# A change to a kernel

A Trainium2 kernel in Tile for eight cores. Each change is traced through the code before it is run; then its result is given, and at the end why.

## The inputs

From the reference program:

~~~python
kernel_name = 'mk_flamingo_gated_d1_seqx_r4_ea3924'
~~~

The reference program's inputs, by name, type and shape, before any split over the cores:

~~~text
x: bfloat16 [4, 512, 256]
ctx_1024: bfloat16 [4, 512, 256]
g_xattn: bfloat16 [1]
g_ffn: bfloat16 [1]
L0_xattn_Wq: bfloat16 [16, 256, 16]
L0_xattn_bq: bfloat16 [16, 16]
L0_xattn_Wk: bfloat16 [16, 256, 16]
L0_xattn_bk: bfloat16 [16, 16]
L0_xattn_Wv: bfloat16 [16, 256, 16]
L0_xattn_bv: bfloat16 [16, 16]
L0_xattn_Wo: bfloat16 [256, 256]
L0_xattn_bo: bfloat16 [256]
L0_ffn_gate_kernel: bfloat16 [256, 8]
L0_ffn_w0_kernel: bfloat16 [8, 256, 512]
L0_ffn_w1_kernel: bfloat16 [8, 256, 512]
L0_ffn_wo_kernel: bfloat16 [8, 512, 256]
~~~

## The kernel

This version passes the check below.

~~~python
import random
from concourse import mybir
from concourse import masks
A = mybir.ActivationFunctionType
OP = mybir.AluOpType
BF = mybir.dt.bfloat16
F32 = mybir.dt.float32
I32 = mybir.dt.int32
U32 = mybir.dt.uint32
ET = mybir.EngineType
NE, C = 8, 64
def input_shard_spec():
    return {
        "x": (("core_a", "core_b"), "hbm", None),
        "ctx_1024": (("core_a", "core_b"), None, None),
    }
class Bank:
    def __init__(self, cls):
        self.cls, self.users, self.t, self.tag = cls, 0, None, None
class Op:
    pass
class Sched:
    HOP = {"PE": 0.19, "ACT": 0.17, "DVE": 0.15, "POOL": 0.10}
    TICK = 3.41333
    BLOCK, FIRST, REFILL, AHEAD = 256, 188, 3.65, 5
    WIDTH = {"C": 32, "D": 64, "N": 128}
    def __init__(self, arrivals, free, banks):
        self.ops, self.writers, self.arr, self.start, self.tags = [], {}, arrivals, dict(free), banks
        self.bias = 0.0
    def op(self, eng, cost, fn, r="", w="", ps=(), cols=0, mode="N", n=0):
        o = Op()
        o.eng, o.cost, o.fn, o.ps, o.cols, o.bias, o.w, o.mode, o.mms = eng, cost, fn, ps, cols, self.bias, w, mode, n
        o.deps, o.arr, o.succ, o.soft, o.n = [], 0.0, [], [], len(self.ops)
        for k in r.split():
            if k in self.writers:
                o.deps += self.writers[k]
            else:
                o.arr = max(o.arr, self.arr[k])
        o.deps = list(dict.fromkeys(o.deps))
        for d in o.deps:
            d.succ.append(o)
        for k in w.split():
            self.writers.setdefault(k, []).append(o)
        for b in ps:
            b.users += 1
        self.ops.append(o)
        return o
    def hop(self, a, b):
        if a.eng == b.eng:
            return 0.0 if a.eng in ("PE", "ACT") else 0.125
        return self.HOP[a.eng]
    def state(self, rng, old=None):
        if old is None:
            return [rng.gauss(0, 0.5) for _ in self.ops], rng.choice((0.0, 0.2, 0.4)), [rng.random() < 0.5 for _ in self.ops], rng.choice((0, 64, 128))
        d, keep, wide, slack = list(old[0]), old[1], list(old[2]), old[3]
        a, b, p = rng.randrange(len(self.byt)), rng.choice((5, 20, 60, 400)), rng.choice((0.05, 0.2, 0.5))
        for i in range(max(0, a - b), min(len(d), a + b)):
            if rng.random() < p:
                d[self.byt[i]] += rng.gauss(0, 0.5)
            if rng.random() < 0.1:
                wide[self.byt[i]] ^= True
        if rng.random() < 0.1:
            keep, slack = rng.choice((0.0, 0.2, 0.4)), rng.choice((0, 64, 128))
        return d, keep, wide, slack
    def plan(self, state, filler):
        shift, keep, wide, slack = state
        ops, engs = self.ops, list(self.start)
        free, tagfree = dict(self.start), {t: 0.0 for t in self.tags}
        pri = [o.pri + d for o, d in zip(ops, shift)]
        left, ready = [len(o.deps) for o in ops], [o.arr for o in ops]
        users, tag = {}, {}
        for o in ops:
            for b in o.ps:
                users[b] = users.get(b, 0) + 1
        avail = {e: [o for o in ops if o.eng == e and not o.deps] for e in engs}
        cols, mode = {3: 4000.0}, "N"
        slot, seen, asked, block = self.FIRST - 140, self.FIRST, 0.0, 0.0
        out, done, end = [], 0, 0.0
        while done < len(ops):
            e = min(engs, key=free.get)
            t = free[e]
            if t > 90:
                return 99.0, out
            best, nxt, soon = None, 1e9, []
            for o in avail[e]:
                rt = ready[o.n]
                new = [b for b in o.ps if b not in tag]
                if new:
                    rt = max(rt, sorted(tagfree[g] for g in new[0].cls)[len(new) - 1])
                if rt <= t + 0.02:
                    rank = pri[o.n] + (keep if e == "PE" and (o.mode == mode or o.mode in "FW" and mode != "S") else 0.0)
                    if best is None or rank > top:
                        best, top = o, rank
                elif rt < 1e8:
                    nxt = min(nxt, rt)
                    if rt < t + 0.25:
                        soon.append((rt, o))
            k = int(t / self.TICK)
            if best is not None:
                hold = [rt for rt, o in soon if pri[o.n] > pri[best.n] + 0.3 and rt - t < 0.6 * best.cost]
                if hold:
                    free[e] = min(hold)
                    continue
            elif e == "PE" and filler[2] < t < filler[3] and nxt > t + 0.06 and cols.get(k, 0) < 3900:
                g = [g for g in filler[1] if tagfree[g] <= t]
                if g:
                    out.append((t, g[0]))
                    slot += 8
                    cols[k] = cols.get(k, 0) + 256
                    free[e] = t + (0.14 if cols.get(k - 1, 0) > 3200 else 0.22)
                    tagfree[g[0]] = t + 0.3
                    continue
            if best is None:
                free[e] = max(t + 0.01, min([free[q] for q in engs if q != e and free[q] > t] + [nxt, t + 0.5]))
                continue
            o = best
            avail[e].remove(o)
            cost, width = o.cost, None
            if e == "PE":
                m = o.mode
                if m in "FW":
                    fast = slot + 64 - (seen - self.BLOCK) > (t - block) * self.BLOCK / self.REFILL + slack
                    m = "N" if m == "W" and (fast or wide[o.n]) else mode if mode != "S" else "C"
                if m != mode:
                    cost += 0.11
                mode, width = m, self.WIDTH.get(m)
                n = 2 * o.mms * (128 // width if o.mode in "FW" else 1)
                slot += n
                while slot >= seen - self.AHEAD:
                    block = max(block + self.REFILL, t + cost * max(0.0, 1 - (slot - seen + self.AHEAD) / max(n, 1)))
                    asked, seen = seen, seen + self.BLOCK
                if asked and slot > asked:
                    over = block - (t + cost * (1 - min(1.0, (slot - asked) / max(n, 1))))
                    cost += max(0.0, over)
                    asked = 0.0
                if k > 3 and cols.get(k - 1, 0) < 3200:
                    cost *= 1.55
                m = int((t + cost) / self.TICK)
                cols[m] = cols.get(m, 0) + o.cols
            for b in o.ps:
                if b not in tag:
                    tag[b] = next(g for g in b.cls if tagfree[g] <= t + 0.02)
                    tagfree[tag[b]] = 1e9
            out.append((t, (o, [tag[b] for b in o.ps], width)))
            free[e] = t + cost
            end = max(end, t + cost)
            for b in o.ps:
                users[b] -= 1
                if not users[b]:
                    tagfree[tag[b]] = t + cost + self.HOP[e]
            for s in o.succ:
                ready[s.n] = max(ready[s.n], t + cost + self.hop(o, s))
                left[s.n] -= 1
                if not left[s.n]:
                    avail[s.eng].append(s)
            done += 1
        return end, out
    def run(self, filler, tries):
        for o in reversed(self.ops):
            o.pri = o.cost + max([s.pri + self.hop(o, s) for s in o.succ] + [s.pri + 0.3 for s in o.soft], default=0.0)
        for o in self.ops:
            o.pri += o.bias
        rng, best = random.Random(1), None
        for n in range(tries):
            s = self.state(rng, best[1] if best and n > tries // 6 else None)
            end, out = self.plan(s, filler)
            if not best or end <= best[0]:
                best = end, s, out
                self.byt = [x[0].n for _, x in sorted(((t, x) for t, x in out if not isinstance(x, str)), key=lambda q: (q[0], q[1][0].n))] if end < 99 else list(range(len(self.ops)))
        end, _, out = best
        for _, (t, x) in sorted(enumerate(out), key=lambda q: (q[1][0], q[0])):
            if isinstance(x, str):
                filler[0](x)
            else:
                o, tags, self.width = x
                o.start = t
                for b, g in zip(o.ps, tags):
                    b.tag = g
                o.fn()
        return end
class K:
    def __init__(self, tc, ins, outs):
        self.tc, self.nc, self.ins, self.outs = tc, tc.nc, ins, outs
    def run(self):
        tc = self.tc
        with tc.sbuf_pool(name="cst", bufs=1) as self.cp, tc.psum_pool(name="ps", bufs=1) as self.pp:
            with tc.manual_schedule(engines={ET.PE, ET.Activation, ET.DVE, ET.Pool, ET.SP}):
                self.body()
    def T(self, shape, dt, name):
        return self.cp.tile(shape, dt, name=name)
    def pt(self, b, shape, dt=F32):
        if b.t is None:
            b.t = self.pp.tile(shape, dt, name=b.tag, tag=b.tag, bufs=1)
        return b.t
    def body(self):
        arr = self.loads()
        self.consts()
        self.B = ("b0", "b1", "b2", "b3")
        self.SC = ("s0", "s1")
        self.S = Sched(arr, {"PE": 11.85, "ACT": 10.2, "DVE": 10.9, "POOL": 10.6}, self.B + self.SC)
        self.op = self.S.op
        self.soft = {}
        self.S.bias = 2.0
        self.front()
        self.gprep()
        self.S.bias = 0.0
        for g in range(16):
            self.S.bias = 2.0 if g < 2 else 0.0
            self.attn(g)
        for hf in range(2):
            self.S.bias = 0.0 if hf else 1.5
            self.chain(hf)
        self.S.bias = 0.0
        for hf in range(2):
            self.ffn(hf)
        self.S.run((self.dummy, self.B, 13.8, 36.0), 1600)
        self.verdict()
    def verdict(self):
        nc, fi = self.nc, self.T([1, 1], I32, "fi")
        nc.vector.tensor_reduce(fi[:], self.every[0][0:1, :, 256:258], mybir.AxisListType.XY, OP.max)
        rv = nc.values_load(fi[0:1, 0:1], min_val=0, max_val=1)
        X, Y = (self.pp.tile([128, 512], F32, name=b + "slow", tag=b, bufs=1) for b in self.B[:2])
        with self.tc.If(rv != 0, preferred_fallthrough_block=False):
            for hf in range(2):
                self.slow(hf, self.o[hf][:, 0:256], X, Y)
                self.send(hf, self.T([128, 8, 256], BF, f"again{hf}"), self.o[hf][:, 0:256])
    def dummy(self, tag):
        b = Bank(self.B)
        b.tag = tag
        self.mw(32, self.pt(b, [128, 256]), self.wm[:, 0:128], self.wm[:, 0:256])
    def loads(self):
        nc, ins, T = self.nc, self.ins, self.T
        self.tdum = T([128, 1], F32, "tdum")
        nc.scalar.activation(self.tdum[:], nc.const_aps.tensor(0.0, [128, 1], F32), A.Exp)
        clk, arr = [9.75, 9.55], {}
        def dma(key, us, out, in_):
            nc.sync.dma_start(out=out, in_=in_)
            clk[1] += 0.36
            clk[0] = max(clk[0], clk[1]) + us
            arr[key] = clk[0] + 0.9
        xv = ins["x"].rearrange("b (t p) d -> p (b t) d", p=128)
        self.x = [T([128, 256], BF, f"x{t}") for t in range(2)]
        dma("x0", 0.2, self.x[0][:], xv[:, 0])
        self.ctx = T([128, 4, 256], BF, "ctx")
        dma("ctx", 0.76, self.ctx[:], ins["ctx_1024"].rearrange("b (t p) d -> p (b t) d", p=128))
        self.wt = {}
        def wload(n, mt):
            for fc in range(2):
                t = self.wt[n, mt, fc] = T([128, 128], BF, f"{n}{mt}{fc}")
                dma(f"{n}{mt}", 0.45, t[:].rearrange("p (h d) -> p h d", d=16),
                    ins["L0_xattn_" + n][8 * mt:8 * mt + 8, fc * 128:fc * 128 + 128, :].rearrange("h p d -> p h d"))
        wload("Wk", 0)
        wload("Wq", 0)
        dma("x1", 0.2, self.x[1][:], xv[:, 1])
        wload("Wk", 1)
        wload("Wq", 1)
        self.bqk = T([128, 2, 2], BF, "bqk")
        self.bv, self.g, self.bo = T([128, 256], BF, "bv"), T([128, 2], BF, "g"), T([128, 256], BF, "bo")
        self.boc, self.gk = T([128, 2], BF, "boc"), T([128, 2, 8], BF, "gk")
        dma("g", 0.11, self.g[:, 0:1], ins["g_xattn"][:].partition_broadcast(128))
        dma("g", 0.11, self.g[:, 1:2], ins["g_ffn"][:].partition_broadcast(128))
        dma("gk", 0.11, self.gk[:], ins["L0_ffn_gate_kernel"].rearrange("(c p) e -> p c e", p=128))
        dma("bv", 0.18, self.bv[:], ins["L0_xattn_bv"].rearrange("h d -> (h d)").partition_broadcast(128))
        wload("Wv", 0)
        wload("Wv", 1)
        dma("boc", 0.11, self.boc[:], ins["L0_xattn_bo"].rearrange("(c p) -> p c", p=128))
        dma("bo", 0.18, self.bo[:], ins["L0_xattn_bo"][:].partition_broadcast(128))
        self.won = T([128, 2, 256], BF, "won")
        dma("won", 0.37, self.won[:], ins["L0_xattn_Wo"].rearrange("(t p) c -> p t c", p=128))
        self.w0, self.w1, self.wo = [], [], []
        for e in range(NE):
            for lst, n, c in ((self.w0, "w0", 2), (self.w1, "w1", 2), (self.wo, "wo", 4)):
                w = T([128, c, 1024 // c], BF, f"{n}_{e}")
                dma(f"{n}_{e}", 0.8, w[:], ins[f"L0_ffn_{n}_kernel"][e].rearrange("(c p) h -> p c h", p=128))
                lst.append(w)
        arr["bqk"] = 13.05
        return arr
    def consts(self):
        nc, T = self.nc, self.T
        for i, n in enumerate(("bk", "bq")):
            nc.gpsimd.dma_start(out=self.bqk[:, 1 - i], in_=self.ins["L0_xattn_" + n].rearrange("h d -> (h d)").rearrange("(m p) -> p m", p=128))
        self.wm = T([128, 512], BF, "wm")
        nc.vector.memset(self.wm[:], 0.0)
        self.idf = T([128, 128], F32, "idf")
        masks.make_identity(nc, self.idf[:])
        ip = T([128, 1], I32, "ip")
        nc.gpsimd.iota(ip[:], pattern=[[0, 1]], base=0, channel_multiplier=1)
        self.nhalf = T([128, 1], F32, "nhalf")
        nc.gpsimd.memset(self.nhalf[:], -0.5)
        self.idb = T([128, 128], BF, "idb")
        nc.vector.tensor_copy(self.idb[:], self.idf[:])
        self.ip, self.mpar = ip, T([128, 2], F32, "mpar")
        ps = self.pp.tile([128, 2, 512], F32, name="s0", tag="s0", bufs=1)
        for i in range(6):
            nc.tensor.matmul(ps[:, i % 2], self.wm[:, 0:128], self.wm[:], start=True, stop=True)
    def mm(self, out, l, r, start=True, stop=True, **kw):
        self.nc.tensor.matmul(out, l, r, start=start, stop=stop, **kw)
    def tr(self, out, in_):
        self.nc.tensor.transpose(out, in_, self.idb[:])
    def mw(self, w, out, l, r, start=True, stop=True):
        w = w or self.S.width
        for c in range(0, 128, w):
            self.mm(out[c:c + w], l[:, c:c + w], r, start, stop, tile_position=(0, c))
    def tw(self, w, out, in_):
        self.mw(w, out, in_, self.idb[:])
    def front(self):
        nc, T, op, V = self.nc, self.T, self.op, self.nc.vector
        self.ctxT = T([128, 2, 512], BF, "ctxT")
        self.xn = [T([128, 256], BF, f"xn{t}") for t in range(2)]
        self.xnT = [T([128, 2, 128], BF, f"xnT{t}") for t in range(2)]
        self.KT = [T([128, 512], BF, f"KT{m}") for m in range(2)]
        self.QT = {(m, t): T([128, 2, 128], BF, f"QT{m}{t}") for m in range(2) for t in range(2)}
        self.bqkf = T([128, 2, 2], F32, "bqkf")
        self.V = T([128, 4, 16, 32], BF, "V")
        op("DVE", 0.07, lambda: V.tensor_copy(self.bqkf[:], self.bqk[:]), r="bqk", w="bqkf")
        ip = self.ip
        op("DVE", 0.07, lambda: V.tensor_scalar(ip[:], ip[:], 4, 1, OP.logical_shift_right, OP.bitwise_and), w="ip")
        op("DVE", 0.07, lambda: V.tensor_copy(self.mpar[:, 1:2], ip[:]), r="ip", w="mpar")
        op("DVE", 0.07, lambda: V.tensor_scalar(self.mpar[:, 0:1], ip[:], -1.0, 1.0, OP.mult, OP.add), r="ip", w="mpar")
        op("POOL", 1.1, lambda: nc.gpsimd.memset(self.V[:, :, :, 16:32], 1.0), w="V1")
        for t in range(2):
            self.ln(f"x{t}", self.x[t][:], self.xn[t][:], f"xn{t}")
            b = Bank(self.B)
            def f(t=t, b=b):
                ps = self.pt(b, [128, 2, 128], F32 if t else BF)
                for fc in range(2):
                    if t:
                        self.tw(0, ps[:, fc], self.xn[t][:, fc * 128:fc * 128 + 128])
                    else:
                        self.tr(ps[:, fc], self.xn[t][:, fc * 128:fc * 128 + 128])
            op("PE", 0.14, f, r=f"xn{t}", w=f"xtp{t}", ps=[b], cols=256, mode="F" if t else "N", n=2)
            op("DVE", 0.33 if t else 0.2, lambda t=t, b=b: V.tensor_copy(self.xnT[t][:], b.t[:]), r=f"xtp{t}", w=f"xnT{t}", ps=[b])
        for fc in range(2):
            b = Bank(self.B)
            def f(fc=fc, b=b):
                ps = self.pt(b, [128, 512], BF)
                for t in range(4):
                    self.tr(ps[:, t * 128:t * 128 + 128], self.ctx[:, t, fc * 128:fc * 128 + 128])
            op("PE", 0.43, f, r="ctx", w=f"ctp{fc}", ps=[b], cols=512, n=4)
            if fc == 0:
                op("ACT", 0.48, lambda b=b: nc.scalar.copy(self.ctxT[:, 0], b.t[:]), r="ctp0", w="ctxT", ps=[b])
            else:
                op("DVE", 0.33, lambda b=b: V.tensor_copy(self.ctxT[:, 1], b.t[:]), r="ctp1", w="ctxT", ps=[b])
        for mt in range(2):
            b = Bank(self.B)
            def f(mt=mt, b=b):
                ps = self.pt(b, [128, 512])
                for fc in range(2):
                    self.mw(0 if mt else 128, ps, self.wt["Wk", mt, fc], self.ctxT[:, fc], fc == 0, fc == 1)
            op("PE", 0.5, f, r=f"ctxT Wk{mt}", w=f"kp{mt}", ps=[b], cols=1024, mode="F" if mt else "N", n=2)
            bi = self.bqkf[:, 1, mt:mt + 1]
            for i in range(2):
                sl = slice(256 * i, 256 * i + 256)
                if mt == 0 and i == 0:
                    op("ACT", 0.36, lambda sl=sl, b=b, bi=bi: nc.scalar.activation(self.KT[0][:, sl], b.t[:, sl], A.Identity, bias=bi),
                       r="kp0 bqkf", w="KT0h0", ps=[b])
                else:
                    op("DVE", 0.39, lambda sl=sl, b=b, bi=bi, mt=mt: V.tensor_scalar(self.KT[mt][:, sl], b.t[:, sl], bi, None, OP.add),
                       r=f"kp{mt} bqkf", w=f"KT{mt}h{i}", ps=[b])
            for t in range(2):
                b = Bank(self.B)
                def f(mt=mt, t=t, b=b):
                    ps = self.pt(b, [128, 128])
                    for fc in range(2):
                        self.mw(0 if mt or t else 128, ps, self.wt["Wq", mt, fc], self.xnT[t][:, fc], fc == 0, fc == 1)
                op("PE", 0.14, f, r=f"xnT{t} Wq{mt}", w=f"qp{mt}{t}", ps=[b], cols=256, mode="F" if mt or t else "N", n=2)
                op("DVE", 0.42, lambda mt=mt, t=t, b=b: V.scalar_tensor_tensor(
                    self.QT[mt, t][:], b.t[:].unsqueeze(1).to_broadcast([128, 2, 128]), self.bqkf[:, 0, mt:mt + 1],
                    self.mpar[:].unsqueeze(2).to_broadcast([128, 2, 128]), OP.add, OP.mult), r=f"qp{mt}{t} bqkf mpar", w=f"QT{mt}{t}", ps=[b])
        bv3 = self.bv[:].rearrange("p (h d) -> p h d", d=16)
        for mt in range(2):
            for k2 in range(2):
                b = Bank(self.B)
                def f(mt=mt, k2=k2, b=b):
                    ps = self.pt(b, [128, 2, 8, 16])
                    for i in range(2):
                        kt = 2 * k2 + i
                        for fc in range(2):
                            self.mw(0, ps[:, i].rearrange("p h d -> p (h d)"), self.ctxT[:, fc, kt * 128:kt * 128 + 128], self.wt["Wv", mt, fc][:], fc == 0, fc == 1)
                op("PE", 0.27, f, r=f"ctxT Wv{mt}", w=f"vp{mt}{k2}", ps=[b], cols=512, mode="F", n=4)
                op("DVE", 0.335, lambda mt=mt, k2=k2, b=b: V.tensor_tensor(
                    self.V[:, 2 * k2:2 * k2 + 2, 8 * mt:8 * mt + 8, 0:16], b.t[:],
                    bv3[:, 8 * mt:8 * mt + 8].unsqueeze(1).to_broadcast([128, 2, 8, 16]), OP.add), r=f"vp{mt}{k2} bv", w=f"V{mt}", ps=[b])
    def ln(self, key, src, dst, out, ps=()):
        nc, T, op, V = self.nc, self.T, self.op, self.nc.vector
        st, mv, rs = T([128, 6], F32, "st" + out), T([128, 2], F32, "mv" + out), T([128, 1], F32, "rs" + out)
        def f():
            nc.gpsimd.tensor_scalar(rs[:], mv[:, 1:2], 1e-5, None, OP.add)
            nc.gpsimd.tensor_tensor(rs[:], rs[:], self.nhalf[:], OP.pow)
        g = src if callable(src) else (lambda: src)
        op("DVE", 0.335, lambda: V.bn_stats(st[:], g()), r=key, w=out + "s", ps=ps)
        op("DVE", 0.075, lambda: V.bn_aggr(mv[:], st[:]), r=out + "s", w=out + "m")
        op("POOL", 0.78, f, r=out + "m", w=out + "r")
        op("DVE", 0.26 if not ps else 0.34, lambda: V.tensor_scalar(dst, g(), mv[:, 0:1], rs[:], OP.subtract, OP.mult), r=f"{key} {out}m {out}r", w=out, ps=ps)
        return rs
    def gprep(self):
        nc, T, op, V = self.nc, self.T, self.op, self.nc.vector
        self.tg = T([128, 2], F32, "tg")
        op("ACT", 0.1, lambda: nc.scalar.activation(self.tg[:], self.g[:], A.Tanh), r="g", w="tg expset")
        self.om, self.ltri, self.io = T([128, 128], BF, "om"), T([128, 128], BF, "ltri"), T([128, 64], I32, "io")
        self.one1 = T([128, 128], BF, "one1")
        self.sl, self.o, self.every = None, [T([128, 258 - 2 * i], BF, f"o{i}") for i in range(2)], [T([128, 8, 258 - 2 * i], BF, f"every{i}") for i in range(2)]
        def f():
            nc.gpsimd.memset(self.om[:], 1.0 / 256)
            masks.make_upper_triangular(nc, self.ltri[:], val=1.0, diag=False)
            nc.gpsimd.iota(self.io[:], pattern=[[1, 64]], base=0, channel_multiplier=0)
            nc.gpsimd.memset(self.o[0][:, 256:258], 0.0)
            nc.gpsimd.memset(self.one1[:], 0.0)
            nc.gpsimd.memset(self.one1[0:1], 1.0)
        op("POOL", 1.0, f, w="om ltri io one1")
        b = Bank(self.B)
        def f():
            ps = self.pt(b, [128, 8])
            for fc in range(2):
                self.mw(0, ps, self.om, self.gk[:, fc], fc == 0, fc == 1)
        op("PE", 0.08, f, r="om gk", w="gps", ps=[b], mode="F", n=2)
        gc, self.ghl = T([128, 2, 8], F32, "gc"), T([128, 2, 2, 8], BF, "ghl")
        op("DVE", 0.085, lambda: V.tensor_tensor(gc[:], self.gk[:], b.t[:].unsqueeze(1).to_broadcast([128, 2, 8]), OP.subtract), r="gps gk", w="gc", ps=[b])
        op("DVE", 0.08, lambda: V.tensor_copy(self.ghl[:, 0], gc[:]), r="gc", w="gh")
        op("DVE", 0.085, lambda: V.tensor_tensor(self.ghl[:, 1], gc[:], self.ghl[:, 0], OP.subtract), r="gc gh", w="gl")
        self.tgbo, self.bob = T([128, 2], F32, "tgbo"), T([128, 2, 128], BF, "bob")
        op("DVE", 0.13, lambda: V.tensor_scalar(self.tgbo[:], self.boc[:], self.tg[:, 0:1], None, OP.mult), r="boc tg", w="tgbo")
        op("DVE", 0.2, lambda: V.tensor_copy(self.bob[:], self.tgbo[:].unsqueeze(2).to_broadcast([128, 2, 128])), r="tgbo", w="bob")
        self.xT = T([128, 2, 256], BF, "xT")
        bx = Bank(self.B)
        def f():
            ps = self.pt(bx, [128, 2, 256])
            for fc in range(2):
                for t in range(2):
                    self.tw(0, ps[:, fc, t * 128:t * 128 + 128], self.x[t][:, fc * 128:fc * 128 + 128])
        op("PE", 0.28, f, r="x0 x1", w="xTp", ps=[bx], cols=512, mode="F", n=4)
        op("DVE", 0.6, lambda: V.tensor_copy(self.xT[:], bx.t[:]), r="xTp", w="xT", ps=[bx])
        self.wg8 = T([128, 2, 8], BF, "wg8")
        bw = Bank(self.B)
        def f():
            ps = self.pt(bw, [128, 2, 8])
            for ct in range(2):
                for ot in range(2):
                    self.mw(0, ps[:, ct], self.won[:, ot, ct * 128:ct * 128 + 128], self.ghl[:, 0, ot], ot == 0, ot == 1)
        op("PE", 0.13, f, r="won gh", w="wgp", ps=[bw], mode="F", n=4)
        op("DVE", 0.14, lambda: V.tensor_scalar(self.wg8[:], bw.t[:], self.tg[:, 0:1], None, OP.mult), r="wgp tg", w="wg8", ps=[bw])
        self.iota8, self.iotac = T([128, 8], F32, "iota8"), T([128, C], BF, "iotac")
        op("DVE", 0.08, lambda: V.tensor_copy(self.iota8[:], self.io[:, 0:8]), r="io", w="iota8")
        op("DVE", 0.1, lambda: V.tensor_scalar(self.iotac[:], self.io[:], 1.0, None, OP.add), r="io", w="iotac")
        self.lx = T([128, 2, 8], F32, "lx")
        bl = Bank(self.B)
        def f():
            ps = self.pt(bl, [128, 2, 2, 8])
            for t in range(2):
                ops = [(l, fc) for fc in range(2) for l in (self.xT[:, fc, t * 128:t * 128 + 128], self.bob[:, fc])]
                for n, (l, fc) in enumerate(ops):
                    self.mw(0, ps[:, t], l, self.ghl[:, :, fc], n == 0, n == len(ops) - 1)
        op("PE", 0.25, f, r="xT gh gl bob", w="lxp", ps=[bl], mode="F", n=8)
        op("DVE", 0.09, lambda: V.tensor_reduce(self.lx[:], bl.t[:].rearrange("p t i e -> p t e i"), mybir.AxisListType.X, OP.add), r="lxp", w="lx", ps=[bl])
        self.woT, self.botg = T([128, 2, 256], BF, "woT"), T([128, 256], BF, "botg")
        bo = Bank(self.B)
        def f():
            ps = self.pt(bo, [128, 2, 256])
            for ct in range(2):
                for ot in range(2):
                    self.tw(0, ps[:, ct, ot * 128:ot * 128 + 128], self.won[:, ot, ct * 128:ct * 128 + 128])
        op("PE", 0.28, f, r="won", w="woTp", ps=[bo], cols=512, mode="F", n=4)
        op("DVE", 0.66, lambda: V.tensor_scalar(self.woT[:], bo.t[:], self.tg[:, 0:1], None, OP.mult), r="woTp tg", w="woT", ps=[bo])
        op("DVE", 0.26, lambda: V.tensor_scalar(self.botg[:], self.bo[:], self.tg[:, 0:1], None, OP.mult), r="bo tg", w="botg")
    def attn(self, g):
        nc, T, op = self.nc, self.T, self.op
        hf, mt, rp, kh = g // 8, (g // 4) % 2, (g // 2) % 2, g % 2
        if g == 0:
            self.pvb = {}
            self.pvs = [T([128, 4, 128], BF, f"pvs{t}") for t in range(2)]
        P = T([128, 2, 2, 2, 128], BF, f"P{g}")
        s = 2 * mt + rp
        b, pvb = Bank(self.SC), self.pvb.setdefault((hf, s), Bank(self.B))
        def f():
            sc = self.pt(b, [128, 2, 2, 2, 128])
            for kl in range(2):
                kt = 2 * kh + kl
                for j in range(2):
                    r = 2 * rp + j
                    self.mm(sc[:, j, kl], self.KT[mt][32 * r:32 * r + 32, kt * 128:kt * 128 + 128], self.QT[mt, hf][32 * r:32 * r + 32],
                            tile_position=(32 * r, 0))
        op("PE", 0.28, f, r=f"KT{mt}h{kh} QT{mt}{hf}" + (f" sc{g - 1}" if g else ""), w=f"sc{g}", ps=[b], cols=256, mode="S", n=4)
        op("ACT", 0.905, lambda: nc.scalar.activation(P[:], b.t[:], A.Exp, scale=0.25), r=f"sc{g} exp{g - 1}" if g else "sc0", w=f"exp{g} expset", ps=[b])
        def f():
            pv = self.pt(pvb, [128, 128])
            for kl in range(2):
                for c in range(4):
                    self.mm(pv[32 * c:32 * c + 32], self.V[:, 2 * kh + kl, 4 * s + c], P[:, c // 2, kl, c % 2],
                            kh == 0 and kl == 0, kh == 1 and kl == 1, tile_position=(0, 32 * c))
        op("PE", 0.14, f, r=f"exp{g} V{mt} V1" + (f" pv{g - 1}" if g % 8 else ""), w=f"pv{g}", ps=[pvb], cols=256, mode="C", n=8)
        if kh:
            op("DVE", 0.2, lambda: nc.vector.tensor_copy(self.pvs[hf][:, s], pvb.t[:]), r=f"pv{g}", w=f"pvs{hf}{s}", ps=[pvb])
    def chain(self, hf):
        nc, op, V = self.nc, self.op, self.nc.vector
        T = lambda shape, dt, name: self.T(shape, dt, f"{name}_{hf}")
        cls = self.B + self.SC if hf else self.B
        k = lambda s: " ".join(q + f"@{hf}" for q in s.split())
        w, md = 0, "F"
        rz, at, atT = T([128, 16], F32, "rz"), T([128, 16, 16], BF, "at"), T([128, 2, 128], BF, "atT")
        bq, bt = Bank(cls), Bank(cls)
        for n, ss in enumerate(((0, 1, 2), (3,))):
            h = slice(4 * ss[0], 4 * ss[-1] + 4)
            def f(ss=ss):
                pq = self.pt(bq, [128, 16, 32])
                for q in ss:
                    self.tw(w, pq[:, 4 * q:4 * q + 4].rearrange("p h d -> p (h d)"), self.pvs[hf][:, q])
            op("PE", 0.08 * len(ss), f, r=" ".join(f"pvs{hf}{q}" for q in ss), w=k(f"pq{n}"), ps=[bq], cols=128 * len(ss), mode=md, n=len(ss))
            op("DVE", 0.08 if n else 0.14, lambda h=h: V.reciprocal(rz[:, h], bq.t[:, h, 16]), r=k(f"pq{n}"), w=k(f"rz{n}"), ps=[bq])
            op("DVE", 0.14 if n else 0.27, lambda h=h: V.tensor_tensor(at[:, h], bq.t[:, h, 0:16], rz[:, h].unsqueeze(2).to_broadcast([128, h.stop - h.start, 16]), OP.mult),
               r=k(f"rz{n}"), w=k(f"at{n}"), ps=[bq])
        for ct in range(2):
            op("PE", 0.08, lambda ct=ct: self.tw(w, self.pt(bt, [128, 2, 128])[:, ct], at[:].rearrange("p h d -> p (h d)")[:, ct * 128:ct * 128 + 128]),
               r=k("at0 at1" if ct else "at0"), w=k(f"atp{ct}"), ps=[bt], cols=128, mode=md, n=1)
            eng = (nc.scalar.copy, "ACT", 0.16) if hf else (V.tensor_copy, "DVE", 0.2)
            op(eng[1], eng[2], lambda ct=ct, e=eng[0]: e(atT[:, ct], bt.t[:, ct]), r=k(f"atp{ct}"), w=k("atT"), ps=[bt])
        bl, bx = Bank(cls), Bank(cls)
        def f():
            lg = self.pt(bl, [128, 8])
            for ct in range(2):
                self.mw(w, lg, atT[:, ct], self.wg8[:, ct], ct == 0, ct == 1)
        op("PE", 0.05, f, r=k("atT") + " wg8", w=k("lg"), ps=[bl], mode=md, n=2)
        def f():
            x1p = self.pt(bx, [128, 256])
            self.mw(w, x1p, self.idb, self.x[hf][:], True, False)
            self.mw(w, x1p, self.one1, self.botg[:], False, False)
        op("PE", 0.27, f, r=k("at0") + f" x{hf} one1 botg", w=k("x1a"), ps=[bx], cols=512, mode=md, n=2)
        def f():
            for ct in range(2):
                self.mw(w, bx.t, atT[:, ct], self.woT[:, ct], False, ct == 1)
        op("PE", 0.27, f, r=k("x1a atT") + " woT", w=k("x1p"), ps=[bx], cols=512, mode=md, n=2)
        lgs, mx = T([128, 8], F32, "lgs"), T([128, 8], F32, "mx")
        e0, mk, rkm = T([128, 8], F32, "e0"), T([128, 8], BF, "mk"), T([128, 8], BF, "rkm")
        op("DVE", 0.08, lambda: V.tensor_tensor(lgs[:], bl.t[:], self.lx[:, hf], OP.add), r=k("lg") + " lx", w=k("lgs"), ps=[bl])
        op("DVE", 0.08, lambda: V.max(mx[:], lgs[:]), r=k("lgs"), w=k("mx"))
        op("DVE", 0.13, lambda: V.tensor_scalar(mk[:], lgs[:], mx[:, 1:2], None, OP.is_ge), r=k("lgs mx"), w=k("mk"))
        op("DVE", 0.13, lambda: V.tensor_scalar(e0[:], lgs[:], mx[:, 0:1], None, OP.is_equal), r=k("lgs mx"), w=k("e0"))
        br = Bank(cls)
        op("PE", 0.03, lambda: self.mw(w, self.pt(br, [128, 8]), self.ltri, mk[:]), r=k("mk") + " ltri", w=k("rk"), ps=[br], mode=md, n=1)
        op("DVE", 0.08, lambda: V.scalar_tensor_tensor(rkm[:], br.t[:], 1.0, mk[:], OP.add, OP.mult), r=k("rk mk"), w=k("rkm"), ps=[br])
        x2b, x1 = T([128, 256], BF, "x2b"), T([128, 256], F32, "x1")
        rs = self.ln(k("x1p"), lambda: bx.t[:], x2b[:], k("x2b"), ps=[bx])
        if hf:
            op("ACT", 0.27, lambda: nc.scalar.copy(x1[:], bx.t[:]), r=k("x1p x2b") + "s", w=k("x1"), ps=[bx])
        else:
            op("DVE", 0.33, lambda: V.tensor_copy(x1[:], bx.t[:]), r=k("x1p"), w=k("x1"), ps=[bx])
        S = [T([128, 4, C], BF, f"S{i}") for i in range(2)]
        xs = [T([128, 2, 4 * C], BF, f"xs{i}") for i in range(2)]
        for i in range(2):
            eng, cost, e = "DVE", 0.335, V
            op(eng, cost, lambda i=i, e=e: e.tensor_tensor(S[i][:], self.iotac[:].unsqueeze(1).to_broadcast([128, 4, C]),
                                                           rkm[:, 4 * i:4 * i + 4].unsqueeze(2).to_broadcast([128, 4, C]), OP.is_equal), r=k("rkm") + " iotac", w=k(f"S{i}"))
            bg = [Bank(cls), Bank(cls)] if hf else [Bank(cls)] * 2
            for fc in range(2):
                def f(i=i, fc=fc, bg=bg):
                    for c in (fc,) if hf else (0, 1):
                        self.mw(0, self.pt(bg[c], [128, 2, 4 * C])[:, c], x2b[:, c * 128:c * 128 + 128], S[i][:].rearrange("p e c -> p (e c)"))
                if hf or not fc:
                    op("PE", 0.14 * (2 - hf), f, r=k(f"x2b S{i}"), w=k(f"xp{i}{fc}" if hf else f"xp{i}0 xp{i}1"), ps=[bg[fc]], cols=256 * (2 - hf), mode=md, n=2 - hf)
                if hf and not fc:
                    op("ACT", 0.27, lambda i=i, fc=fc, bg=bg: nc.scalar.copy(xs[i][:, fc], bg[fc].t[:, fc]), r=k(f"xp{i}{fc}"), w=k(f"xs{i}"), ps=[bg[fc]])
                else:
                    op("DVE", 0.33, lambda i=i, fc=fc, bg=bg: V.tensor_copy(xs[i][:, fc], bg[fc].t[:, fc]), r=k(f"xp{i}{fc}"), w=k(f"xs{i}"), ps=[bg[fc]])
        df, hr, th, wab = T([128, 1], F32, "df"), T([128, 1], F32, "hr"), T([128, 1], F32, "th"), T([128, 1], F32, "wab")
        wb, wg, Sw, SwT = T([128, 8], F32, "wb"), T([128, 8], BF, "wg"), T([128, 8, C], BF, "Sw"), T([128, 4, 128], BF, "SwT")
        op("DVE", 0.07, lambda: V.tensor_tensor(df[:], mx[:, 0:1], mx[:, 1:2], OP.subtract), r=k("mx"), w=k("df"))
        op("DVE", 0.07, lambda: V.tensor_scalar(hr[:], rs[:], 0.5, None, OP.mult), r=k("x2b") + "r", w=k("hr"))
        op("ACT", 0.19, lambda: nc.scalar.activation(th[:], df[:], A.Tanh, scale=hr[:]), r=k("df hr"), w=k("th"))
        op("DVE", 0.07, lambda: V.tensor_scalar(wab[:], th[:], -0.5, 0.5, OP.mult, OP.add), r=k("th"), w=k("wb"))
        op("DVE", 0.13, lambda: V.tensor_scalar(wb[:], mk[:], wab[:], None, OP.mult), r=k("wb mk"), w=k("wbb"))
        op("DVE", 0.14, lambda: V.scalar_tensor_tensor(wg[:], e0[:], th[:], wb[:], OP.mult, OP.add), r=k("th wbb e0"), w=k("wg"))
        for i in range(2):
            op("POOL", 0.57, lambda i=i: nc.gpsimd.tensor_tensor(Sw[:, 4 * i:4 * i + 4], S[i][:], wg[:, 4 * i:4 * i + 4].unsqueeze(2).to_broadcast([128, 4, C]), OP.mult),
               r=k(f"wg S{i}"), w=k("Sw"))
        bs = Bank(cls)
        def f():
            ps = self.pt(bs, [128, 4, 128])
            for p in range(4):
                self.tw(0, ps[:, p], Sw[:, 2 * p:2 * p + 2].rearrange("t e c -> t (e c)"))
        op("PE", 0.28, f, r=k("Sw"), w=k("SwTp"), ps=[bs], cols=512, mode="F", n=4)
        op("ACT", 0.48, lambda: nc.scalar.copy(SwT[:], bs.t[:]), r=k("SwTp"), w=k("SwT"), ps=[bs])
        cl, fg, fs = T([128, 16], F32, "cl"), T([128, 32], BF, "fg"), T([1, 1], F32, "fs")
        op("DVE", 0.08, lambda: V.tensor_scalar(cl[:], rz[:], 1e-20, 1e20, OP.max, OP.min), r=k("rz0 rz1"), w=k("cl"))
        op("DVE", 0.08, lambda: V.tensor_tensor(fg[:, 0:16], cl[:], rz[:], OP.is_equal), r=k("cl"), w=k("fg"))
        op("DVE", 0.08, lambda: V.tensor_scalar(fg[:, 16:24], rkm[:], C + 0.5, None, OP.is_le), r=k("rkm"), w=k("fg"))
        op("DVE", 0.08, lambda: V.tensor_scalar(fg[:, 24:32], mk[:], -0.0625, None, OP.mult), r=k("mk"), w=k("fg"))
        bf = Bank(cls)
        op("PE", 0.05, lambda: self.mw(0, self.pt(bf, [128, 32]), self.om, fg[:]), r=k("fg") + " om", w=k("fgs"), ps=[bf], mode="F", n=1)
        op("DVE", 0.08, lambda: V.tensor_reduce(fs[:], bf.t[0:1, :], mybir.AxisListType.X, OP.add), r=k("fgs"), w=k("fs"), ps=[bf])
        op("DVE", 0.08, lambda: V.tensor_scalar(self.o[0][0:1, 256 + hf:257 + hf], fs[:], (24 * 128 - 16.03125) / 256, None, OP.is_lt), r=k("fs"), w=f"flag{hf}")
        if not hf:
            self.xs, self.x1, self.SwT = [], [], []
        self.xs.append(xs), self.x1.append(x1), self.SwT.append(SwT)
    def ffn(self, hf):
        nc, op, V = self.nc, self.op, self.nc.vector
        T = lambda shape, dt, name: self.T(shape, dt, f"{name}_{hf}")
        cls = self.B + self.SC if hf else self.B
        k = lambda s: " ".join(q + f"@{hf}" for q in s.split())
        xs, ysb, ht = self.xs[hf], T([128, 4, 256], BF, "ysb"), []
        nt = 2
        for e in range(NE):
            ab = Bank(cls + (self.SC if not hf and e > 1 else ()))
            if hf == 0 and e == nt:
                op("ACT", 1.4, lambda: nc.scalar.activation(self.tdum[:], self.tdum[:], A.Silu), r="expset", w="siluset")
            def f(e=e, ab=ab):
                ps = self.pt(ab, [128, 2, 4, C])
                for i, w in enumerate((self.w0[e], self.w1[e])):
                    for j in range(4):
                        for fc in range(2):
                            self.mw(0, ps[:, i, j], w[:, fc, j * 128:j * 128 + 128], xs[e // 4][:, fc, e % 4 * C:e % 4 * C + C], fc == 0, fc == 1)
            w = op("PE", 0.53, f, r=k(f"xs{e // 4}") + f" w0_{e} w1_{e}" + (" " + k(f"w01{e - 1}") if e else "") + (" sc15" if e > 1 else ""), w=k(f"w01{e}"), ps=[ab], cols=1024, mode="W", n=16)
            i = 8 * hf + e
            for q in self.soft.get(i, []):
                q.soft.append(w)
            self.soft.setdefault(i + 1, []).append(w)
            h = T([128, 4, C], BF, f"ht{e}")
            ht.append(h)
            th = T([128, 4, C], F32, f"tha{e}")
            if hf == 0 and e < nt:
                u = T([128, 4, C], F32, f"ua{e}")
                op("ACT", 0.265, lambda ab=ab, th=th: nc.scalar.activation(th[:], ab.t[:, 0], A.Tanh, scale=0.5), r=k(f"w01{e}"), w=k(f"th{e}") + " expset", ps=[ab])
                op("DVE", 0.335, lambda ab=ab, th=th, u=u: V.scalar_tensor_tensor(u[:], th[:], 1.0, ab.t[:, 0], OP.add, OP.mult), r=k(f"th{e}"), w=k(f"u{e}"), ps=[ab])
                op("DVE", 0.335, lambda ab=ab, u=u, h=h: V.scalar_tensor_tensor(h[:], u[:], 0.5, ab.t[:, 1], OP.mult, OP.mult), r=k(f"u{e}"), w=k(f"ht{e}"), ps=[ab])
            else:
                op("ACT", 0.265, lambda ab=ab, th=th: nc.scalar.activation(th[:], ab.t[:, 0], A.Silu), r=k(f"w01{e}") + " siluset", w=k(f"th{e}"), ps=[ab])
                op("DVE", 0.335, lambda ab=ab, th=th, h=h: V.tensor_tensor(h[:], th[:], ab.t[:, 1], OP.mult), r=k(f"th{e}"), w=k(f"ht{e}"), ps=[ab])
            if e % 2:
                p, b = e // 2, Bank(cls)
                def f(p=p, b=b):
                    py = self.pt(b, [128, 256])
                    for j in range(4):
                        for i in range(2):
                            self.mm(py[64 * i:64 * i + 64], ht[2 * p + i][:, j], self.wo[2 * p + i][:, j], j == 0, j == 3, tile_position=(0, 64 * i))
                q = op("PE", 0.53, f, r=k(f"ht{e - 1} ht{e}") + f" wo_{e - 1} wo_{e}", w=k(f"py{p}"), ps=[b], cols=1024, mode="D", n=8)
                self.soft.setdefault(8 * hf + 2 * p + 4, []).append(q)
                op("ACT", 0.265, lambda p=p, b=b: nc.scalar.copy(ysb[:, p], b.t[:]), r=k(f"py{p}"), w=k(f"ysb{p}"), ps=[b])
        b = Bank(cls)
        def f(ps):
            acc = self.pt(b, [128, 256])
            for p in ps:
                self.mw(0, acc, self.SwT[hf][:, p], ysb[:, p], p == 0, p == 3)
        op("PE", 0.4, lambda: f((0, 1, 2)), r=k("SwT ysb0 ysb1 ysb2"), w=k("acc0"), ps=[b], cols=768, mode="F", n=3)
        op("PE", 0.13, lambda: f((3,)), r=k("SwT ysb3 acc0"), w=k("acc"), ps=[b], cols=256, mode="F", n=1)
        o = self.o[hf][:, 0:256]
        op("DVE", 0.4, lambda: V.scalar_tensor_tensor(o, b.t[:], self.tg[:, 1:2], self.x1[hf][:], OP.mult, OP.add), r=k("acc x1"), w=k("o"), ps=[b])
        q = op("POOL", 0.3, lambda: self.send(hf, self.every[hf], self.o[hf][:]), r=k("o") + ("" if hf else " flag0 flag1"))
        self.soft.setdefault(8 * hf + 13, []).append(q)
    def slow(self, hf, o, X, Y):
        nc, V = self.nc, self.nc.vector
        if self.sl is None:
            t = lambda shape, dt, n: self.T(shape, dt, "slow_" + n)
            self.sl = (t([128, 512], BF, "P"), t([128, 512], BF, "PT"), t([128, 256], BF, "at"), t([128, 2, 128], BF, "atT"), t([128, 256], F32, "x1"),
                       t([128, 256], BF, "x2b"), t([128, 2, 128], BF, "x2T"), t([128, 512], F32, "th"), t([128, 512], BF, "ht"), t([128, 256], F32, "acc"),
                       [t([128, 8], F32, f"a{i}") for i in range(8)], t([128, 8], U32, "ix"), [t([128, 1], F32, f"s{i}") for i in range(8)], t([128, 6], F32, "st"))
        P, PT, at, atT, x1, x2b, x2T, th, ht, acc, a8, ix, s1, st = self.sl
        for h in range(16):
            mt, r, par = h // 8, h % 8 // 2, h % 2
            q = slice(32 * r, 32 * r + 32)
            self.mm(X[:], self.QT[mt, hf][q, par], self.KT[mt][q], tile_position=(32 * r, 0))
            V.max(a8[0][:], X[:])
            V.tensor_scalar(s1[0][:], a8[0][:, 0:1], -0.25, None, OP.mult)
            nc.scalar.activation(P[:], X[:], A.Exp, bias=s1[0][:], scale=0.25)
            for kt in range(4):
                self.mm(Y[:, kt * 128:kt * 128 + 128], P[:, kt * 128:kt * 128 + 128], self.idb[:])
            nc.scalar.copy(PT[:], Y[:])
            for kt in range(4):
                self.mm(X[:, 0:17], PT[:, kt * 128:kt * 128 + 128], self.V[:, kt, h, 0:17], kt == 0, kt == 3)
            V.reciprocal(s1[1][:], X[:, 16:17])
            V.tensor_scalar(at[:, 16 * h:16 * h + 16], X[:, 0:16], s1[1][:], None, OP.mult)
        for ct in range(2):
            self.mm(Y[:, ct * 128:ct * 128 + 128], at[:, ct * 128:ct * 128 + 128], self.idb[:])
        V.tensor_copy(atT[:].rearrange("p c t -> p (c t)"), Y[:, 0:256])
        for ct in range(2):
            self.mm(X[:, 0:8], atT[:, ct], self.wg8[:, ct], ct == 0, ct == 1)
        lgs, mx, ixf, e0, e1, wg = a8[1:7]
        V.tensor_tensor(lgs[:], X[:, 0:8], self.lx[:, hf], OP.add)
        x1p = Y[:, 0:256]
        self.mm(x1p, self.idb[:], self.x[hf][:], True, False)
        self.mm(x1p, self.one1[:], self.botg[:], False, False)
        for ct in range(2):
            self.mm(x1p, atT[:, ct], self.woT[:, ct], False, ct == 1)
        V.max(mx[:], lgs[:])
        V.max_index(ix[:], mx[:], lgs[:])
        V.tensor_copy(ixf[:], ix[:])
        V.tensor_scalar(e0[:], self.iota8[:], ixf[:, 0:1], None, OP.is_equal)
        V.tensor_scalar(e1[:], self.iota8[:], ixf[:, 1:2], None, OP.is_equal)
        V.bn_stats(st[:], x1p)
        V.bn_aggr(a8[7][:, 0:2], st[:])
        mean, rs, df, hr, t1 = a8[7][:, 0:1], s1[2], s1[3], s1[4], s1[5]
        V.tensor_scalar(rs[:], a8[7][:, 1:2], 1e-5, None, OP.add)
        nc.gpsimd.tensor_tensor(rs[:], rs[:], self.nhalf[:], OP.pow)
        V.tensor_copy(x1[:], x1p)
        V.tensor_scalar(x2b[:], x1p, mean, rs[:], OP.subtract, OP.mult)
        V.tensor_tensor(df[:], mx[:, 0:1], mx[:, 1:2], OP.subtract)
        V.tensor_scalar(hr[:], rs[:], 0.5, None, OP.mult)
        nc.scalar.activation(t1[:], df[:], A.Tanh, scale=hr[:])
        V.tensor_scalar(s1[6][:], t1[:], 0.5, 0.5, OP.mult, OP.add)
        V.tensor_scalar(s1[7][:], t1[:], -0.5, 0.5, OP.mult, OP.add)
        V.tensor_scalar(e1[:], e1[:], s1[7][:], None, OP.mult)
        V.scalar_tensor_tensor(wg[:], e0[:], s1[6][:], e1[:], OP.mult, OP.add)
        for fc in range(2):
            self.mm(X[:, fc * 128:fc * 128 + 128], x2b[:, fc * 128:fc * 128 + 128], self.idb[:])
        V.tensor_copy(x2T[:].rearrange("p c t -> p (c t)"), X[:, 0:256])
        V.memset(acc[:], 0.0)
        for e in range(NE):
            for D, w in ((X, self.w0[e]), (Y, self.w1[e])):
                for j in range(4):
                    for fc in range(2):
                        self.mm(D[:, j * 128:j * 128 + 128], w[:, fc, j * 128:j * 128 + 128], x2T[:, fc], fc == 0, fc == 1)
            nc.scalar.activation(th[:], X[:], A.Silu)
            V.tensor_tensor(ht[:], th[:], Y[:], OP.mult)
            for j in range(4):
                self.mm(X[:, 0:256], ht[:, j * 128:j * 128 + 128], self.wo[e][:, j], j == 0, j == 3)
            V.scalar_tensor_tensor(acc[:], X[:, 0:256], wg[:, e:e + 1], acc[:], OP.mult, OP.add)
        V.scalar_tensor_tensor(o, acc[:], self.tg[:, 1:2], x1[:], OP.mult, OP.add)
    def send(self, hf, every, o):
        nc, tc = self.nc, self.tc
        with tc.collective(replica_groups=[list(range(8))], shared_outs=[every[:]], sems=1) as cc:
            (recv,) = cc.sems
            cc.remote_dma_broadcast_einops(every[:], o, remote_sem=recv, repeat="R p f -> S p R f")
            cc.wait_inc(recv, 16, acquire=[every[:]])
        out = self.outs[0].rearrange("b (r t p) d -> t p (b r) d", r=2, t=2)
        nc.sync.dma_start(out=out[hf], in_=every[:, :, 0:256])
def kernel(tc, ins, outs):
    K(tc, ins, outs).run()
~~~

## The check

Each version is built for the chip and then run in the instruction-level simulator with its race detector on. The run must end, and the outputs must be finite and agree with the reference within bounds. A version can fail by a data race, a semaphore race, a deadlock, NaN or inf, wrong values, a read of memory that it has not written, or a refusal by the build. The simulator fills memory that was never written with NaN and refuses most reads of bytes that still belong to an earlier tile. Tile gives a tile its slot at its first write; tiles of one tag take their slots in the order in which the code first writes them, while other ready work may be reordered; a deadlock over slots is found when the kernel is built.

## Change 1, to the kernel above

~~~diff
--- before.py
+++ after.py
@@ -30,6 +30,7 @@
     def op(self, eng, cost, fn, r="", w="", ps=(), cols=0, mode="N", n=0):
         o = Op()
         o.eng, o.cost, o.fn, o.ps, o.cols, o.bias, o.w, o.mode, o.mms = eng, cost, fn, ps, cols, self.bias, w, mode, n
+        o.tail = 0.0
         o.deps, o.arr, o.succ, o.soft, o.n = [], 0.0, [], [], len(self.ops)
         for k in r.split():
             if k in self.writers:
@@ -143,7 +144,7 @@
                     tagfree[tag[b]] = 1e9
             out.append((t, (o, [tag[b] for b in o.ps], width)))
             free[e] = t + cost
-            end = max(end, t + cost)
+            end = max(end, t + cost + o.tail)
             for b in o.ps:
                 users[b] -= 1
                 if not users[b]:
@@ -213,7 +214,7 @@
         self.S.bias = 0.0
         for hf in range(2):
             self.ffn(hf)
-        self.S.run((self.dummy, self.B, 13.8, 36.0), 1600)
+        self.S.run((self.dummy, self.B, 13.8, 36.0), 1500)
         self.verdict()
     def verdict(self):
         nc, fi = self.nc, self.T([1, 1], I32, "fi")
@@ -464,32 +465,28 @@
         op("DVE", 0.26, lambda: V.tensor_scalar(self.botg[:], self.bo[:], self.tg[:, 0:1], None, OP.mult), r="bo tg", w="botg")
     def attn(self, g):
         nc, T, op = self.nc, self.T, self.op
-        hf, mt, rp, kh = g // 8, (g // 4) % 2, (g // 2) % 2, g % 2
+        hf, mt, kt = g // 8, (g // 4) % 2, g % 4
         if g == 0:
             self.pvb = {}
             self.pvs = [T([128, 4, 128], BF, f"pvs{t}") for t in range(2)]
-        P = T([128, 2, 2, 2, 128], BF, f"P{g}")
-        s = 2 * mt + rp
-        b, pvb = Bank(self.SC), self.pvb.setdefault((hf, s), Bank(self.B))
-        def f():
-            sc = self.pt(b, [128, 2, 2, 2, 128])
-            for kl in range(2):
-                kt = 2 * kh + kl
-                for j in range(2):
-                    r = 2 * rp + j
-                    self.mm(sc[:, j, kl], self.KT[mt][32 * r:32 * r + 32, kt * 128:kt * 128 + 128], self.QT[mt, hf][32 * r:32 * r + 32],
-                            tile_position=(32 * r, 0))
-        op("PE", 0.28, f, r=f"KT{mt}h{kh} QT{mt}{hf}" + (f" sc{g - 1}" if g else ""), w=f"sc{g}", ps=[b], cols=256, mode="S", n=4)
+        P = T([128, 4, 2, 128], BF, f"P{g}")
+        b, pvb = Bank(self.SC), [self.pvb.setdefault((hf, 2 * mt + rp), Bank(self.B)) for rp in range(2)]
+        def f():
+            sc = self.pt(b, [128, 4, 2, 128])
+            for r in (0, 2, 1, 3):
+                self.mm(sc[:, r], self.KT[mt][32 * r:32 * r + 32, kt * 128:kt * 128 + 128], self.QT[mt, hf][32 * r:32 * r + 32], tile_position=(32 * r, 0))
+        op("PE", 0.14, f, r=f"KT{mt}h{kt // 2} QT{mt}{hf}" + (f" sc{g - 1}" if g else ""), w=f"sc{g}", ps=[b], cols=256, mode="S", n=4)
         op("ACT", 0.905, lambda: nc.scalar.activation(P[:], b.t[:], A.Exp, scale=0.25), r=f"sc{g} exp{g - 1}" if g else "sc0", w=f"exp{g} expset", ps=[b])
         def f():
-            pv = self.pt(pvb, [128, 128])
-            for kl in range(2):
+            for rp in range(2):
+                pv = self.pt(pvb[rp], [128, 128])
                 for c in range(4):
-                    self.mm(pv[32 * c:32 * c + 32], self.V[:, 2 * kh + kl, 4 * s + c], P[:, c // 2, kl, c % 2],
-                            kh == 0 and kl == 0, kh == 1 and kl == 1, tile_position=(0, 32 * c))
-        op("PE", 0.14, f, r=f"exp{g} V{mt} V1" + (f" pv{g - 1}" if g % 8 else ""), w=f"pv{g}", ps=[pvb], cols=256, mode="C", n=8)
-        if kh:
-            op("DVE", 0.2, lambda: nc.vector.tensor_copy(self.pvs[hf][:, s], pvb.t[:]), r=f"pv{g}", w=f"pvs{hf}{s}", ps=[pvb])
+                    self.mm(pv[32 * c:32 * c + 32], self.V[:, kt, 8 * mt + 4 * rp + c], P[:, 2 * rp + c // 2, c % 2], kt == 0, kt == 3, tile_position=(0, 32 * c))
+        op("PE", 0.14, f, r=f"exp{g} V{mt} V1" + (f" pv{g - 1}" if g % 8 else ""), w=f"pv{g}", ps=pvb, cols=256, mode="C", n=8)
+        if kt == 3:
+            for rp in range(2):
+                s = 2 * mt + rp
+                op("DVE", 0.2, lambda s=s, rp=rp: nc.vector.tensor_copy(self.pvs[hf][:, s], pvb[rp].t[:]), r=f"pv{g}", w=f"pvs{hf}{s}", ps=[pvb[rp]])
     def chain(self, hf):
         nc, op, V = self.nc, self.op, self.nc.vector
         T = lambda shape, dt, name: self.T(shape, dt, f"{name}_{hf}")
@@ -643,6 +640,7 @@
         o = self.o[hf][:, 0:256]
         op("DVE", 0.4, lambda: V.scalar_tensor_tensor(o, b.t[:], self.tg[:, 1:2], self.x1[hf][:], OP.mult, OP.add), r=k("acc x1"), w=k("o"), ps=[b])
         q = op("POOL", 0.3, lambda: self.send(hf, self.every[hf], self.o[hf][:]), r=k("o") + ("" if hf else " flag0 flag1"))
+        q.tail = 0.0 if hf else 4.5
         self.soft.setdefault(8 * hf + 13, []).append(q)
     def slow(self, hf, o, X, Y):
         nc, V = self.nc, self.nc.vector
~~~

### Trace

1. The hunks in order.
   - `o.tail = 0.0` in `Sched.op`: a planner number only.
   - `end = max(end, t + cost + o.tail)`: the score of a plan. No buffer is touched.
   - `1600` becomes `1500`: the number of plans tried.
   - `attn`: g now decodes to `hf, mt, kt`. `P` and the score tile become `[128, 4, 2, 128]`, and four row tiles r write one score tile (tags s0/s1). `pvb` becomes a pair of banks (tags b0 to b3), with accumulation over kt 0..3. The two `pvs` copies come at `kt == 3`.
   - `ffn`: `q.tail = 0.0 if hf else 4.5` on the send op.

2. Planner hunks. Does every op have `tail` before `plan` reads it? `o.tail = 0.0` is set in the constructor path, and `self.ffn(hf)` overwrites it before `self.S.run`. With tail 4.5 on the hf=0 send, `end` may grow, but the failure test is `t > 90`, on the engine clock, and 99 stays far above a normal score. The seed logic compares `n > tries // 6`, now 250. This closes: only the choice among plans changes.

3. Indices of the new loop. g = 0: hf 0, mt 0, kt 0. g = 3: kt 3. g = 6: mt 1, kt 2. g = 15: hf 1, mt 1, kt 3. The keys lhs `self.KT[mt][32 * r:32 * r + 32, kt * 128:kt * 128 + 128]` covers 32 partitions and 128 keys, and kt 3 ends at column 512, the tile's width. The read key is `KT{mt}h{kt // 2}`. Half 0 covers columns 0..255, so kt 0 and 1, and half 1 covers kt 2 and 3. Each read has its writer.

4. Do the heads match? A row group r has 32 partitions, two heads of 16, split by `mpar` in the middle axis of QT. So `sc[:, r, par]` is head 8mt + 2r + par. The pv matmul reads `P[:, 2 * rp + c // 2, c % 2]`, head 8mt + 2(2rp + c//2) + c%2 = 8mt + 4rp + c. The V index is `8 * mt + 4 * rp + c`. For mt 1, rp 1, c 3 both give 15. The values agree, and the slot s = 2mt + rp is the one that `chain` expects in `pvs{hf}{q}`.

5. pv accumulation. For each (hf, mt), two banks, one per rp. In each, column tile c writes partitions 32c..32c+31, a quadrant of its own. `kt == 0` starts and `kt == 3` stops. The op order is forced by `pv{g - 1}` within an hf. Can a start in one quadrant clear another group's bits? The Trainium skill's PSUM page makes the zero region bank by written quadrant, so groups in four quadrants are independent. The two rp groups lie in different banks. All pv matmuls use the full K of 128, so different c are column tiles, which may share a bank. This closes.

6. Does holding two b banks through four trips starve the planner? `new[0].cls` with `[len(new) - 1]` requires two free tags, and the assignment marks the first 1e9 before it looks for the second. At pv8 the pair for (0, 1) can still be held, four in all, but pv7 needs no new bank and the two DVE copies follow, which free them. With one pair held, two banks remain. The hf=0 chain holds `bx` for long and uses `bq`, `bt`, `bl`, `br`, `bg`, `bs` and `bf` in short turns, so one of two suffices. 1500 randomised plans include such orders. No deadlock is shown. `users` in `plan` is counted per bank through `ps=pvb`, a list, and `ps=[pvb[rp]]`, so release is right.

7. Score tile placement. `[128, 4, 2, 128]` fp32 is 1024 values, 4 KiB, two banks. s0 and s1 take four banks and b0..b3 the other four, eight in total as before. `sc[:, r]` is 256 fp32, 1 KiB. So r = 0 takes bytes 0..1023 and r = 1 takes 1024..2047, both in the first bank, while r = 2 and r = 3 take the second. One matmul of 256 columns stays inside one bank, so the operand is legal.

8. What orders the four score matmuls? The loop is `for r in (0, 2, 1, 3)` with `tile_position=(32 * r, 0)`: four different row tiles of the array, K = 32. Issue: row tile 0 to bank A, row tile 2 to bank B, row tile 1 to bank A, row tile 3 to bank B. All four output to partitions 0..127, so every quadrant of a bank is shared by two row tiles. Nothing lies between the four calls but the loop, and no other engine reads the tile until the Exp op.

9. Do row tiles 0 and 1 overlap in time? The Trainium skill's TensorE page says matmuls on distinct row groups run concurrently, with starts about 4 ns apart; each streams 256 columns, about 107 ns warm. One matmul to bank B between them delays row tile 1 by a few nanoseconds, not by a whole stream. The alternating order (0, 2, 1, 3) therefore does not separate the two writers of bank A. The planner's new cost of 0.14 for four matmuls of 256 columns also counts on more than two running at a time.

10. Is this overlap permitted? The Trainium skill's PSUM page states that different row tiles may not access one PSUM bank at the same time and that software must synchronise them; measured, it raises a collision error at four or more columns per matmul. Disjoint columns do not help, since the conflict is by bank and quadrant. Tile gives two TensorE instructions queue order only, which does not cover row tiles, so no semaphore appears between r = 0 and r = 1.

11. Was the earlier form the same? It had `sc[:, j, kl]` with r = 2rp + j: j selected the bank, so bank A saw only row tile 2rp and bank B only 2rp + 1. The two kl trips on one bank used the same row tile. The new layout removes that one-row-tile-per-bank property.

12. Remaining places. The next write to the same s tag comes after the Exp read of the old tile, a wait on another engine. Each start in bank A clears bits of the sibling's columns, but nothing accumulates there, so the data is unaffected. `P` keeps 2 KiB per partition, so SBUF does not grow. The send op changes only in `tail`.

13. Weighing. Steps 2 to 7 find indices, accumulation, banks and planner consistent, so values would be right if the writes did not meet. Step 10 finds two row tiles writing one bank with nothing between them, in every score op from g = 0, on every schedule. The forecast is a PSUM bank conflict between unordered TensorE writes in the score tile. The remaining doubt is whether the detector treats queue order on TensorE as enough.

Verdict before the run: it fails with a data race (chance of passing: 20 in 100).

### Result

The version failed with a data race.

~~~text
concourse.bass_interp.WorkerRaceCondition: Worker process crashed during simulation: 1 (exit code 1), 2 (exit code 1), 3 (exit code 1), 4 (exit code 1), 5 (exit code 1), 6 (exit code 1), 7 (exit code 1), 8 (exit code 1)
Worker 1 raised bass_rust.PsumBankConflict: PSUM bank conflict (core 0): PE WRITE(s0_430) and the earlier PE WRITE(s0_430) both use PSUM bank 0, partitions 0-31, and nothing orders them: the earlier instruction is PE instruction #66 and engine PE is only synchronized with PE instructions through #56. PSUM collision: two Tensor Engine matmuls from different row tiles (stationary operands at SBUF partitions 0 and 32, tiling mode 32x128) write the same PSUM bank quadrant (partitions 0-127 and 0-127) without ordering. The PE array runs different row tiles of one tiling mode concurrently; on trn2 t [cut]
Prior Instruction I-431 :  PE Matmult wait:S[DVE_88]>=15 out=[dt.float32@s0_430_set:[[1024, 128], [1, 256]]] in=[dt.bfloat16@QT00_226_set:[[256, 32], [1, 256]], dt.bfloat16@KT0_224_set:[[512, 32], [1, 128]]] start_tensor_calc=True stop_tensor_calc=True tile_size=(32, 128) tile_position=(0, 0) ldweights=False  layer=timed_kernel
Current Instruction I-433 :  PE Matmult out=[dt.float32@s0_430_set+256:[[1024, 128], [1, 256]]] in=[dt.bfloat16@QT00_226_set+8192:[[256, 32], [1, 256]], dt.bfloat16@KT0_224_set+16384:[[512, 32], [1, 128]]] start_tensor_calc=True stop_tensor_calc=True tile_size=(32, 128) tile_position=(32, 0) ldweights=False  layer=timed_kernel
Prior Instruction Traceback:
File "kernel.py", line 722, in kernel
K(tc, ins, outs).run()
File "kernel.py", line 189, in run
self.body()
File "kernel.py", line 217, in body
self.S.run((self.dummy, self.B, 13.8, 36.0), 1500)
File "kernel.py", line 180, in r
~~~

## Trying a fix

Steps 8 to 10 hold. The pair is I-431, r = 0 at `tile_position=(0, 0)`, and I-433, r = 1 at (32, 0), offset +256, both in bank 0 of `s0_430`. PE is synchronised only through #56, before #66. The repair must give each bank one row tile; two 64-row tiles of 512 columns do.

~~~diff
--- before.py
+++ after.py
@@ -291,5 +291,5 @@
         self.idb = T([128, 128], BF, "idb")
         nc.vector.tensor_copy(self.idb[:], self.idf[:])
-        self.ip, self.mpar = ip, T([128, 2], F32, "mpar")
+        self.ip, self.mpar = ip, T([128, 4], F32, "mpar")
         ps = self.pp.tile([128, 2, 512], F32, name="s0", tag="s0", bufs=1)
         for i in range(6):
@@ -311,12 +311,12 @@
         self.xnT = [T([128, 2, 128], BF, f"xnT{t}") for t in range(2)]
         self.KT = [T([128, 512], BF, f"KT{m}") for m in range(2)]
-        self.QT = {(m, t): T([128, 2, 128], BF, f"QT{m}{t}") for m in range(2) for t in range(2)}
+        self.QT = {(m, t): T([128, 4, 128], BF, f"QT{m}{t}") for m in range(2) for t in range(2)}
         self.bqkf = T([128, 2, 2], F32, "bqkf")
         self.V = T([128, 4, 16, 32], BF, "V")
         op("DVE", 0.07, lambda: V.tensor_copy(self.bqkf[:], self.bqk[:]), r="bqk", w="bqkf")
         ip = self.ip
-        op("DVE", 0.07, lambda: V.tensor_scalar(ip[:], ip[:], 4, 1, OP.logical_shift_right, OP.bitwise_and), w="ip")
-        op("DVE", 0.07, lambda: V.tensor_copy(self.mpar[:, 1:2], ip[:]), r="ip", w="mpar")
-        op("DVE", 0.07, lambda: V.tensor_scalar(self.mpar[:, 0:1], ip[:], -1.0, 1.0, OP.mult, OP.add), r="ip", w="mpar")
+        op("DVE", 0.07, lambda: V.tensor_scalar(ip[:], ip[:], 4, 3, OP.logical_shift_right, OP.bitwise_and), w="ip")
+        for h in range(4):
+            op("DVE", 0.07, lambda h=h: V.tensor_scalar(self.mpar[:, h:h + 1], ip[:], float(h), None, OP.is_equal), r="ip", w="mpar")
         op("POOL", 1.1, lambda: nc.gpsimd.memset(self.V[:, :, :, 16:32], 1.0), w="V1")
         for t in range(2):
@@ -366,7 +366,7 @@
                         self.mw(0 if mt or t else 128, ps, self.wt["Wq", mt, fc], self.xnT[t][:, fc], fc == 0, fc == 1)
                 op("PE", 0.14, f, r=f"xnT{t} Wq{mt}", w=f"qp{mt}{t}", ps=[b], cols=256, mode="F" if mt or t else "N", n=2)
-                op("DVE", 0.42, lambda mt=mt, t=t, b=b: V.scalar_tensor_tensor(
-                    self.QT[mt, t][:], b.t[:].unsqueeze(1).to_broadcast([128, 2, 128]), self.bqkf[:, 0, mt:mt + 1],
-                    self.mpar[:].unsqueeze(2).to_broadcast([128, 2, 128]), OP.add, OP.mult), r=f"qp{mt}{t} bqkf mpar", w=f"QT{mt}{t}", ps=[b])
+                op("DVE", 0.68, lambda mt=mt, t=t, b=b: V.scalar_tensor_tensor(
+                    self.QT[mt, t][:], b.t[:].unsqueeze(1).to_broadcast([128, 4, 128]), self.bqkf[:, 0, mt:mt + 1],
+                    self.mpar[:].unsqueeze(2).to_broadcast([128, 4, 128]), OP.add, OP.mult), r=f"qp{mt}{t} bqkf mpar", w=f"QT{mt}{t}", ps=[b])
         bv3 = self.bv[:].rearrange("p (h d) -> p h d", d=16)
         for mt in range(2):
@@ -470,11 +470,11 @@
             self.pvb = {}
             self.pvs = [T([128, 4, 128], BF, f"pvs{t}") for t in range(2)]
-        P = T([128, 4, 2, 128], BF, f"P{g}")
+        P = T([128, 8, 128], BF, f"P{g}")
         b, pvb = Bank(self.SC), [self.pvb.setdefault((hf, 2 * mt + rp), Bank(self.B)) for rp in range(2)]
         def f():
-            sc = self.pt(b, [128, 4, 2, 128])
-            for r in (0, 2, 1, 3):
-                self.mm(sc[:, r], self.KT[mt][32 * r:32 * r + 32, kt * 128:kt * 128 + 128], self.QT[mt, hf][32 * r:32 * r + 32], tile_position=(32 * r, 0))
-        op("PE", 0.14, f, r=f"KT{mt}h{kt // 2} QT{mt}{hf}" + (f" sc{g - 1}" if g else ""), w=f"sc{g}", ps=[b], cols=256, mode="S", n=4)
+            sc = self.pt(b, [128, 8, 128])
+            for i in range(2):
+                self.mm(sc[:, 4 * i:4 * i + 4], self.KT[mt][64 * i:64 * i + 64, kt * 128:kt * 128 + 128], self.QT[mt, hf][64 * i:64 * i + 64], tile_position=(64 * i, 0))
+        op("PE", 0.22, f, r=f"KT{mt}h{kt // 2} QT{mt}{hf}" + (f" sc{g - 1}" if g else ""), w=f"sc{g}", ps=[b], cols=512, mode="S", n=2)
         op("ACT", 0.905, lambda: nc.scalar.activation(P[:], b.t[:], A.Exp, scale=0.25), r=f"sc{g} exp{g - 1}" if g else "sc0", w=f"exp{g} expset", ps=[b])
         def f():
@@ -482,5 +482,5 @@
                 pv = self.pt(pvb[rp], [128, 128])
                 for c in range(4):
-                    self.mm(pv[32 * c:32 * c + 32], self.V[:, kt, 8 * mt + 4 * rp + c], P[:, 2 * rp + c // 2, c % 2], kt == 0, kt == 3, tile_position=(0, 32 * c))
+                    self.mm(pv[32 * c:32 * c + 32], self.V[:, kt, 8 * mt + 4 * rp + c], P[:, 4 * rp + c], kt == 0, kt == 3, tile_position=(0, 32 * c))
         op("PE", 0.14, f, r=f"exp{g} V{mt} V1" + (f" pv{g - 1}" if g % 8 else ""), w=f"pv{g}", ps=pvb, cols=256, mode="C", n=8)
         if kt == 3:
@@ -652,5 +652,5 @@
         P, PT, at, atT, x1, x2b, x2T, th, ht, acc, a8, ix, s1, st = self.sl
         for h in range(16):
-            mt, r, par = h // 8, h % 8 // 2, h % 2
+            mt, r, par = h // 8, h % 8 // 2, h % 4
             q = slice(32 * r, 32 * r + 32)
             self.mm(X[:], self.QT[mt, hf][q, par], self.KT[mt][q], tile_position=(32 * r, 0))
~~~

Each score bank now takes one matmul, row tile 0 or 64, so no pair of row tiles meets in a bank. The mask picks one 16-row head of four per half; the slow path indexes it by `h % 4`. QT grows by 2 KiB per partition in all. Left to doubt are acceptance of a 64-row tile, the comparison on an int32 input, and a second fault hidden behind the first, such as the paired pv banks. Chance of passing: 80 in 100.

The patched version passed the check.

The run confirms the patched layout and accepts the 64-row tiles and the int32 comparison; the patched version was not run on a chip. The patch cures the fault: row tiles 0 and 64 write different banks. It gives up the overlap of four row tiles for two and doubles the masked QT columns. The sentence before the patch, that the repair "must give each bank one row tile", is too strong, since a semaphore wait between row tiles would also order them.

## Why change 1 failed

The rule is in the message and in the Trainium skill's PSUM page: different row tiles may not write one bank quadrant at the same time, and software must order them. Before the change, `sc[:, j, kl]` with `r = 2 * rp + j` let j pick the bank, so each bank had one row tile.

The hazard is the chip's too: the PSUM page measures a collision error for such pairs at four or more columns per matmul, and these have 256.

The trace in hindsight. Steps 8 to 10 decided it, and step 11 correctly named the old layout's protection.

The first result settles step 13's doubt: the detector does not accept TensorE queue order between different row tiles of one tiling mode that write the same PSUM bank quadrant. Step 6's sentence that 1500 plans "include such orders" was a guess; the build reached simulation, so no slot deadlock was found while building. The patched version keeps the change's paired pv banks and its one score op per key tile, and it passed, so no second fault showed behind the first.

To carry over. When a change rearranges a PSUM tile written by row-tiled matmuls, compute the byte offset of each row tile's output and check that no 2 KiB bank and quadrant receives unordered writes from two row tiles of one tiling mode; alternating the issue order does not separate them.
